# Transformer layer: gated recurrence, attention and top-2 mixture of experts

A Trainium2 kernel in raw Bass, and a series of changes to it. Each change is traced through the code, then its result is given.

The kernel takes 8192 tokens as 64 tiles of 128 and normalises them in eight octets: DVE computes moments, Pool the powers, the scalar engine and Pool each normalise half of `xh`, and PE transposes it into banks 4 to 7. The scalar engine and DVE then split the transposed octets into high and low float16 parts in `HTS`, which feed a gated recurrence. Attention over 16 heads follows, with `QK` and `VA` buffers reused across batches. Each token is then routed to two of eight experts: Pool scatters rows to DRAM, PE runs blocks of 256 rows through the two expert layers, and the results are gathered and combined. Every engine has its own stream, and hand-written semaphores order all reuse of buffers and banks.

## The inputs

The reference program's inputs, by name, type and shape:

~~~text
L0_attn_x: float32 [32, 256, 128]
L0_attn_W_hg: float32 [384, 128]
L0_attn_b_hg: float32 [384]
L0_attn_W_out: float32 [128, 192]
L0_attn_b_out: float32 [128]
L0_attn_h0: float32 [192]
L0_ffn_ln1_g: float32 [128]
L0_ffn_ln1_b: float32 [128]
L0_ffn_ln2_g: float32 [128]
L0_ffn_ln2_b: float32 [128]
L0_ffn_Wq: float32 [128, 128]
L0_ffn_Wk: float32 [128, 128]
L0_ffn_Wv: float32 [128, 128]
L0_ffn_Wo: float32 [128, 128]
L0_ffn_Wg: float32 [128, 8]
L0_ffn_W1: float32 [8, 128, 512]
L0_ffn_b1: float32 [8, 512]
L0_ffn_W2: float32 [8, 512, 128]
L0_ffn_b2: float32 [8, 128]
~~~

## The kernel

This version passes the check below. Parts that the changes do not touch are left out, as marked.

~~~python
from contextlib import ExitStack
import numpy as np
import concourse.bass as bass
from concourse import mybir
ALU = mybir.AluOpType
ACT = mybir.ActivationFunctionType
AX = mybir.AxisListType
F32 = mybir.dt.float32
F16 = mybir.dt.float16
I32 = mybir.dt.int32
U32 = mybir.dt.uint32
P = 128
D = 128
NB, SL = 32, 256
T = NB * SL
NT = T // P
NG = NT // 4
NO = NT // 8
DI = 192
HC = DI // 2
HK = 64
NCH = DI // HK
H, DH = 16, 8
NE, F = 8, 512
FC = F // P
BS = 256
# ... lines 27 to 33 left out
NBLK = BLK0[-1]
HN, HBLK = TILE0[1], BLK0[1]
EPS = 1e-5
MUL = 32.0
BIG = 3.0e38
C_ID = 0
C_TRI = C_ID + P
C_KEY = C_TRI + P
C_END = C_KEY + NE
# ... lines 43 to 51 left out
def layer_kernel(nc, x, w_hg, b_hg, w_out, b_out, h0, g1, be1, g2, be2, wq, wk, wv, wo, wg, w1, b1,
# ... lines 53 to 55 left out
    xs = nc.dram_tensor("expert_in", (NBLK * BS, 2 * D), F16, kind="Internal").ap()
    ys = nc.dram_tensor("expert_out", (NBLK * BS, D), F32, kind="Internal").ap()
    hl_dram = nc.dram_tensor("qk_parts", (NB, P, 4, SL), F16, kind="Internal").ap()
    ctx = ExitStack()
    with ctx:
        def sb(name, shape, dt=F32):
            return ctx.enter_context(nc.sbuf_tensor(name, shape, dt))
        def sem(name):
            return ctx.enter_context(nc.semaphore(name))
        bank = [ctx.enter_context(nc.psum_tensor(f"bank{k}", [P, 512], F32)) for k in range(8)]
# ... lines 66 to 69 left out
        X = sb("X", [P, NT, D])
        HT = sb("HT", [P, T])
        HTS = HT[:, :].bitcast(F16).rearrange("p (c t) -> p c t", c=2)
        MH = HT[:, :].rearrange("p (n d) -> p n d", d=D)
        V32 = MH
        MHL = HT[:, :].bitcast(F16).rearrange("p (n d) -> p n d", d=2 * D)
        Z = sb("Z", [P, NT, D])
# ... lines 77 to 102 left out
        QK = [sb(f"QK{s}", [P, 4, 2, SL], F16) for s in range(4)]
        VA = [sb(f"VA{s}", [P, 16, 64]) for s in range(2)]
        arena = sb("arena", [P, 6976])
        at = [0]
        def view(n, dt=F32):
            words = n if dt == F32 else n // 2
            v = arena[:, at[0]:at[0] + words]
            at[0] += words
            assert at[0] <= 6976
            return v if dt == F32 else v.bitcast(dt)
        def gate_view(k, s):
            return zflat[:, (3 * k + s) * 512:(3 * k + s + 1) * 512]
# ... lines 115 to 118 left out
        bo_hi = zflat[:, 7040:7040 + D // 2].bitcast(F16)
        ot = [view(NCH * 512).rearrange("p (c t) -> p c t", c=NCH) for _ in range(2)]
        zero = view(512)
        at[0] = 0
        hl = [view(2 * 4 * SL, F16).rearrange("p (b c t) -> p b c t", b=2, c=4) for _ in range(2)]
        htg = [view(2 * 512, F16).rearrange("p (c t) -> p c t", c=2) for _ in range(2)]
        at[0] = 0
        PT = [view(512) for _ in range(8)]
        CT = view(512).rearrange("p (a t) -> p a t", a=2)
        nmax = [view(2 * H).rearrange("p (t h) -> p t h", t=2) for _ in range(2)]
        nmt = [view(SL, F16)[0:H, :] for _ in range(2)]
        rden = view(2 * H).rearrange("p (t h) -> p t h", t=2)
        CN = view(2 * D).rearrange("p (t d) -> p t d", t=2)
        CNT = view(SL)
        at[0] = 0
        MT = [view(2 * 512) for _ in range(2)]
        at[0] = 2048
        by_pair = [view(HN * NE) for _ in range(9)]
        by_token = [view(HN) for _ in range(9)]
        w_2, dif = by_token[5:7]
        tot, off, nblk, endb, cnti = (view(NE) for _ in range(5))
        blkc = view(HBLK * NE)[0:1, :].rearrange("p (b e) -> p b e", e=NE)
        blkf = sb("blkf", [1, HBLK])
        blke = sb("blke", [1, NBLK], I32)
        cntn = sb("cntn", [P, NE], I32)
        idx = sb("idx", [P, 2, NT], U32)
        wts = sb("wts", [P, 2, NT])
        at[0] = 0
        XT = [view(2 * BS, F16).rearrange("p (c t) -> p c t", c=2) for _ in range(4)]
        G32 = [view(FC * BS) for _ in range(2)]
        GH = [view(FC * BS, F16) for _ in range(2)]
        GL = [view(FC * BS, F16) for _ in range(2)]
        YB = [view(2 * D).rearrange("p (h d) -> p h d", h=2) for _ in range(2)]
        at[0] = 0
        gat = [Z, MH]
        ob = [view(4 * D).rearrange("p (n d) -> p n d", n=4) for _ in range(2)]
        cmb = view(4 * D).rearrange("p (n d) -> p n d", n=4)
        const_in = sem("const_in")
        hg_in = sem("hg_in")
# ... lines 158 to 160 left out
        more_in = sem("more_in")
        x_in = [sem(f"x_in{k}") for k in range(NO)]
        dve_own = sem("dve_own")
        pool_own = sem("pool_own")
        zero_ready = sem("zero_ready")
        rows_clear = sem("rows_clear")
        ones_ready = sem("ones_ready")
        preset = sem("preset")
        bout_ready = sem("bout_ready")
        whg_ready = sem("whg_ready")
# ... lines 171 to 236 left out
        lg_done = sem("lg_done")
        tot_ready = sem("tot_ready")
        cnt_sum = sem("cnt_sum")
        dif_ready = sem("dif_ready")
        exp6 = sem("exp6")
        idx_ready = sem("idx_ready")
        tab_ready = sem("tab_ready")
        route_done = sem("route_done")
        scattered = [sem(f"scattered{k}") for k in range(2)]
        xt_in = [sem(f"xt_in{k}") for k in range(4)]
        x7_ready = sem("x7_ready")
        hi5_ready = sem("hi5_ready")
        b1_done = sem("b1_done")
        b1_added = sem("b1_added")
        w1_own = sem("w1_own")
        id_ready = sem("id_ready")
        up_done = sem("up_done")
        gelu_done = sem("gelu_done")
        gl_ready = sem("gl_ready")
# ... lines 256 to 264 left out
        NPAR = 24
        LEAD = 26
        def flat(ap):
            return ap.rearrange("p a d -> p (a d)")
        def tiles(buf, i):
            return buf[:, 4 * i:4 * i + 4, :]
        def octet(buf, j):
            return buf[:, 8 * j:8 * j + 8, :]
        def used(eng, sem_, n):
            if not isinstance(n, int) or n >= 1:
                eng.wait_ge(sem_, n)
        def blocks(eng, first, body, second_part=None):
            for b in range(first, 4):
                body(b, b % 4)
            cut = HBLK // 4 - 2
            for r0, r1 in ((1, cut), (cut, NBLK // 4 - 2)) if second_part else ((1, NBLK // 4 - 2),):
                if second_part and r0 == cut:
                    second_part()
                with eng.Fori(r0, r1) as r:
                    for q in range(4):
                        body(4 * r + q, q)
            for b in range(NBLK - 8, NBLK):
                body(b, b % 4)
        def exists(b):
            return not isinstance(b, int) or 0 <= b < NBLK
        block = ctx.enter_context(nc.Block())
        @block.sync
        def _(sp):
            def load_x(j):
                sp.dma_start(octet(X, j), x_tok[:, 8 * j:8 * j + 8, :]).then_inc(x_in[j], 16)
            def par(dst, src):
                sp.dma_start(dst, src, allow_slow_non_contiguous=True).then_inc(params_in, 16)
            def per_channel(h, col, src):
                for c, lo, hi, u, at_ in ((0, 0, 64, 0, 0), (1, 64, 96, 0, 0), (1, 0, 32, 1, 32), (2, 32, 96, 1, 0)):
                    par(col[64 * h + at_:64 * h + at_ + hi - lo, :, c:c + 1], src[lo:hi, u::2])
            def more(dst, src):
                sp.dma_start(dst, src).then_inc(more_in, 16)
            load_x(0)
            sp.dma_start(cst[:, :], const).then_inc(const_in, 16)
# ... lines 304 to 310 left out
            load_x(5)
            sp.wait_ge(preset, 2)
            for r in range(4):
                sp.dma_start(bo32[32 * r:32 * r + 1, :], b_out).then_inc(bout_in, 16)
# ... lines 315 to 326 left out
            more(b2s[:, :, :], b2.rearrange("(a e) d -> a e d", a=1).broadcast_to([P, NE, D]))
            sp.wait_ge(x_in[NO - 1], 16)
            sp.wait_ge(zero_ready, 1)
            rows = NBLK * BS // P
            xz = xs.rearrange("(p r) d -> p (r d)", r=rows)
            for k in range(rows * D // 512):
                sp.dma_start(xz[:, 1024 * k:1024 * k + 1024], zero.bitcast(F16)).then_inc(rows_clear, 16)
            sp.wait_ge(qk_zero, 4)
            for s in range(4):
                sp.dma_start(QK[s][31::32, :, :, :].rearrange("j g c t -> j (g c t)"), const_sel).then_inc(edge_in, 16)
            for i in range(NG):
                sp.wait_ge(hi_ready, i + 1)
# ... lines 339 to 351 left out
            def load_max(n):
                sp.wait_ge(nmt_ready, n + 1)
                sp.dma_start(QK[n % 4][31::32, :, 0, :], nmt[n % 2])\
                  .then_inc(nmt_in[n % 4], 16)
            for n in range(3):
# ... lines 357 to 367 left out
            for n in range(1, NB):
                if n + 2 < NB:
                    load_qk(n + 2)
                load_max(n)
                if n < 2 * NE:
                    load_weight(n - 1)
                if n == 2 * NE - 1:
                    load_weight(n)
            def store_block(b, s):
                sp.wait_ge(yb_ready, b + 1)
                sp.dma_start(ys[bass.ds(b * BS, BS), :].rearrange("(h p) d -> p h d", p=P), YB[s])\
                  .then_inc(yb_out[s], 16)
            def load_block(b, q):
                sp.dma_start_transpose(XT[q], xs[bass.ds(b * BS, BS), :]).then_inc(xt_in[q], 16)
            def blocks_io(b, q):
                if exists(b + 4):
                    sp.wait_ge(up_done, b + 1)
                    load_block(b + 4, q)
                store_block(b, q % 2)
            sp.wait_ge(tab_ready, 2)
            sp.wait_ge(scattered[0], 32 * HN)
            for q in range(4):
                load_block(q, q)
            blocks(sp, 0, blocks_io, second_part=lambda: sp.wait_ge(scattered[1], 32 * (NT - HN)))
            for i in range(NG):
                sp.wait_ge(comb, i + 1)
                sp.dma_start(out_tok[:, 4 * i:4 * i + 4, :], ob[i % 2]).then_inc(o_out[i % 2], 16)
            for s in range(2):
                sp.wait_ge(o_out[s], 16 * NG // 2)
        @block.gpsimd
        def _(pool):
            nc.gpsimd.memset(mhalf[:, :, :], -0.5).then_inc(preset, 1)
            def power(j, ready, done, n):
                pool.wait_ge(ready, j + 1)
                nc.gpsimd.tensor_tensor(rr[j % 2][:, 0:n, :], vv[j % 2][:, 0:n, :], mhalf[:, 0:n, :], ALU.pow)\
                    .then_inc(done, 1)
            def scaled(dst, src, j, n, t):
                return nc.gpsimd.tensor_scalar(dst, src, rr[j % 2][:, n, t:t + 1], nmr[j % 2][:, n, t:t + 1],
                                               ALU.mult, ALU.add)
            def power1(j):
                if j >= 2:
                    pool.wait_ge(tp1, j - 1)
                power(j, norm1, rs1, 1)
            def normed1(j):
                pool.wait_ge(nmr1, j + 1)
                if j >= 2:
                    pool.wait_ge(tp1, j - 1)
                for t in range(4, 8):
                    last = scaled(xh[j % 2][:, t, :], X[:, 8 * j + t, :], j, 0, t)
                last.then_inc(xh1p, 1)
            nc.gpsimd.memset(bo32, 0.0).then_inc(preset, 1)
            nc.gpsimd.memset(zero, 0.0).then_inc(zero_ready, 1)
            nc.gpsimd.memset(bo16[:, :, :], 0.0).then_inc(preset, 1)
            nc.gpsimd.memset(ones16[:, :], 1.0).then_inc(preset, 1)
            pool.wait_ge(preset, 1)
            power1(0)
            for j in range(NO):
                if j + 1 < NO:
                    power1(j + 1)
                normed1(j)
                if j == 2:
                    pool.wait_ge(hg_in, 16)
                    nc.gpsimd.tensor_copy(whg[:, 0, :], whg_in).then_inc(whg_ready, 1)
                if j == 3:
                    pool.wait_ge(whg_ready, 1)
                    nc.gpsimd.tensor_tensor(whg[:, 1, :], whg_in, whg[:, 0, :], ALU.subtract).then_inc(whg_ready, 1)
                if j == 4:
                    pool.wait_ge(bout_in, 64)
                    nc.gpsimd.tensor_copy(bo_hi, bo32).then_inc(pool_own, 1)
                    pool.wait_ge(pool_own, 1)
                    for h in range(2):
                        nc.gpsimd.tensor_copy(bo16[64 * h:64 * h + 1, 0, :], bo_hi[64 * h:64 * h + 1, :])\
                            .then_inc(bout_ready, 1)
                        pool.wait_ge(bout_ready, 2 * h + 1)
                        nc.gpsimd.tensor_tensor(bo16[64 * h + 32:64 * h + 33, 0, :], bo32[64 * h + 32:64 * h + 33, :],
                                                bo_hi[64 * h + 32:64 * h + 33, :], ALU.subtract).then_inc(bout_ready, 1)
                        pool.wait_ge(bout_ready, 2 * h + 2)
                if j == 5:
                    pool.wait_ge(qkv_in, 48)
                    for a in range(2):
                        for gp in range(2):
                            nc.gpsimd.tensor_copy(
                                w3[:, a, :].rearrange("p (j d g) -> p g j d", d=DH, g=4)[:, 2 * gp:2 * gp + 2, :, :],
                                w3_in[:, a, 64 * gp:64 * gp + 64].rearrange("p (j g d) -> p g j d", g=2, d=DH))\
                                .then_inc(w3_perm, 1)
                    nc.gpsimd.tensor_copy(w3[:, 2, :], w3_in[:, 2, :]).then_inc(w3_perm, 1)
            nc.gpsimd.tensor_copy(id16[:, :], ident).then_inc(id_ready, 1)
            for s in range(4):
                nc.gpsimd.memset(QK[s][:, :, :, :].rearrange("p g c t -> p (g c t)"), 0.0).then_inc(qk_zero, 1)
            nc.gpsimd.memset(ones[:, :], 1.0).then_inc(ones_ready, 1)
            for s in range(2):
                nc.gpsimd.memset(VA[s][:, :, :], 0.0).then_inc(pool_own, 1)
            pool.wait_ge(b3_done, 1)
            nc.gpsimd.tensor_scalar(w3[:, :, :], w3[:, :, :], aff[:, 0:1], 1.0, ALU.mult, ALU.mult)\
                .then_inc(pool_own, 1)
            pool.wait_ge(pool_own, 4)
            nc.gpsimd.tensor_copy(w3h[:, :, :], w3[:, :, :]).then_inc(w3_ready, 1)
            for s in range(2):
                for gg in range(2):
                    nc.gpsimd.memset(VA[s][:, :, 48 * gg + DH:48 * gg + DH + 1], 1.0).then_inc(preset, 1)
            pool.wait_ge(w3_ready, 1)
            nc.gpsimd.tensor_tensor(w3l[:, :, :], w3[:, :, :], w3h[:, :, :], ALU.subtract).then_inc(w3_ready, 1)
            pool.wait_ge(preset, 8)
            def power3(j):
                if j >= 2:
                    pool.wait_ge(z_act, 2 * j - 2)
                power(j, norm3, rs3, 2)
            def normed3(i):
                j = i // 2
                pool.wait_ge(nmr3, j + 1)
                if i >= 4:
                    pool.wait_ge(tp3, i - 3)
# ... lines 480 to 485 left out
            power3(0)
            for j in range(NO):
                normed3(2 * j)
                normed3(2 * j + 1)
                if j + 1 < NO:
                    power3(j + 1)
            def expand(b):
                pool.wait_ge(v3_ready, b // 2 + 1)
                if b >= 2:
                    pool.wait_ge(pv_done, 4 * (b - 2) + 4)
                src = V32[:, 2 * b:2 * b + 2, :].rearrange("p k (h e d) -> p (k h) e d", e=2, d=DH)
                dst = VA[b % 2][:, :, :].rearrange("p a c -> p (a c)")
                for gg in range(2):
                    last = nc.gpsimd.tensor_copy(
                        VA[b % 2][:, :, 48 * gg:48 * gg + DH], src[:, :, gg, :])
                    last.then_inc(va_ready, 1)
            def split_weight(k):
# ... lines 503 to 505 left out
                if k < NE:
                    pool.wait_ge(b1_done, k + 1)
                    nc.gpsimd.tensor_scalar(src, src, aff[:, 2:3], 1.0, ALU.mult, ALU.mult).then_inc(w1_own, 1)
                    pool.wait_ge(w1_own, k + 1)
                nc.gpsimd.tensor_copy(whi[:, e, :], src).then_inc(wsplit, 1)
                pool.wait_ge(wsplit, 2 * k + 1)
                nc.gpsimd.tensor_tensor(wlo[:, e, :], src, whi[:, e, :], ALU.subtract).then_inc(wsplit, 1)
            pool.wait_ge(rows_clear, 16 * (NBLK * BS // 512))
            expand(0)
            expand(1)
# ... lines 516 to 520 left out
            def power5(j):
                if j >= 2:
                    pool.wait_ge(xh5a, j - 1)
                power(j, norm5, rs5, 1)
            def lo5(j):
                pool.wait_ge(hi5_ready, j + 1)
                nc.gpsimd.tensor_tensor(octet(MHL, j)[:, :, D:2 * D], xh[j % 2][:, :, :], octet(MHL, j)[:, :, 0:D],
                                        ALU.subtract).then_inc(mh_ready, 1)
            def norm5_step(j, first):
                power5(j)
                if j > first:
                    lo5(j - 1)
                nc.gpsimd.tensor_tensor(octet(X, j), octet(X, j), octet(Z, j), ALU.add).then_inc(base_ready, 1)
            def scatter(n, k):
                pool.indirect_dma_start(xs, bass.IndirectOffsetOnAxis(idx[:, k, n:n + 1], 0),
                                        MHL[:, n, :], None).then_inc(scattered[n // HN], 16)
            for j in range(OCT0[1]):
                norm5_step(j, 0)
# ... lines 539 to 552 left out
            lo5(NO - 1)
            pool.wait_ge(mh_ready, NO)
            pool.wait_ge(idx_ready, 2)
            for n in range(HN, NT):
                for k in range(2):
                    ahead = 2 * (n - HN) + k - 8
                    if ahead >= 0:
                        pool.wait_ge(down_done, ahead * (HBLK - 10) // (2 * (NT - HN) - 8) + 1)
                    scatter(n, k)
            pool.wait_ge(base_ready, NO)
            pool.wait_ge(scattered[0], 32 * HN)
            pool.wait_ge(scattered[1], 32 * (NT - HN))
            for part in range(2):
                for s in range(2):
                    pool.wait_ge(yb_out[s], 8 * BLK0[part + 1])
                for n in range(TILE0[part], TILE0[part + 1]):
                    done = gat_in[1 + (n - HN) // 4 if part else 0]
                    for k in range(2):
                        if part == 0:
                            pool.wait_ge(down_done, HBLK + (2 * n + k) * (HBLK - 2) // (2 * HN) + 1)
                        pool.indirect_dma_start(gat[k][:, n, :], None, ys[0:BS * BLK0[part + 1], :],
                                                bass.IndirectOffsetOnAxis(idx[:, k, n:n + 1], 0))\
                            .then_inc(done, 16)
        @block.scalar
        def _(act):
            def copy(dst, src):
                return nc.scalar.activation(dst, src, ACT.Copy)
            def normed1(j):
                act.wait_ge(nmr1, j + 1)
                if j >= 2:
                    act.wait_ge(tp1, j - 1)
                for t in range(4):
                    last = nc.scalar.activation(xh[j % 2][:, t, :], X[:, 8 * j + t, :], ACT.Identity,
                                                bias=nmr[j % 2][:, 0, t:t + 1], scale=rr[j % 2][:, 0, t:t + 1])
                last.then_inc(xh1a, 1)
            def hi1(j):
                act.wait_ge(tp1, j + 1)
                for h in range(2):
                    last = copy(HTS[:, 0, 1024 * j + 512 * h:1024 * j + 512 * h + 512], bank[4 + 2 * (j % 2) + h][:, :])
                last.then_inc(xt_hi, 1)
            for j in range(NO):
                if j >= 1:
                    hi1(j - 1)
                normed1(j)
            hi1(NO - 1)
            act.wait_ge(b3_done, 1)
            copy(bqkv[:, :], bank[3][:, 0:3]).then_inc(b3_ready, 1)
            act.wait_ge(bias_ready, 1)
            nc.scalar.activation(h0g[:, :], h0s[:, :], ACT.Sigmoid).then_inc(h0_sig, 1)
            def gates(u):
                s, c, k = u % 3, u % NCH, u % 2
                H_, G_ = bank[2 * k][:, :], bank[2 * k + 1][:, :]
                if u >= 3:
# ... lines 606 to 610 left out
                nc.scalar.activation(ag[s], G_, ACT.Sigmoid, bias=bh2[:, 1, c:c + 1], scale=-1.0).then_inc(sig_g, 1)
            for u in range(NCH * NO):
                gates(u)
            def zed(i):
# ... lines 615 to 621 left out
            def hi3(i):
                act.wait_ge(tp3, i + 1)
                if i >= 2:
                    act.wait_ge(qkv_done, i - 1)
                copy(htg[i % 2][:, 0, :], bank[6 + i % 2][:, :]).then_inc(ht_hi, 1)
            def parts3(i):
                s = i % 2
# ... lines 629 to 644 left out
            def exp_step(t):
                act.wait_ge(st_done, t + 1)
                if t >= 8:
                    act.wait_ge(pv_done, t // 4 - 1)
                nc.scalar.activation(PT[t % 8], bank[2 + t % 2][:, :], ACT.Exp, scale=DH ** -0.5)\
                    .then_inc(exp_done, 1)
            def max_evac(n):
                act.wait_ge(nmt_done, n + 1)
                if n >= 2:
                    act.wait_ge(nmt_in[(n - 2) % 4], 16 * ((n - 2) // 4 + 1))
                nc.scalar.activation(nmt[n % 2], bank[7][0:H, 0:SL], ACT.Copy, scale=1.0 / MUL)\
                    .then_inc(nmt_ready, 1)
            def ctx_evac(b):
                act.wait_ge(pv_done, 4 * b + 4)
                if b:
                    act.wait_ge(ctt_done, b)
                copy(CT, bank[4 + b % 2][:, :].rearrange("p (a t) -> p a t", a=2)).then_inc(ct_ready, 1)
            def cnt_evac(b):
                act.wait_ge(cnt_done, b + 1)
                nc.scalar.activation(CNT, bank[6][:, 0:SL], ACT.Identity, bias=bqkv[:, 2:3]).then_inc(cnt_ready, 1)
# ... lines 665 to 692 left out
            def rows5(j):
                act.wait_ge(xh5a, j + 1)
                act.wait_ge(xh5d, j + 1)
                copy(octet(MHL, j)[:, :, 0:D], xh[j % 2][:, :, :]).then_inc(hi5_ready, 1)
            for part in range(2):
                if part:
# ... lines 699 to 701 left out
                    normed5(j)
                    if j > OCT0[part]:
                        evac5(j - 1)
                    rows5(j)
                evac5(OCT0[part + 1] - 1)
                act.wait_ge(dif_ready, part + 1)
                n = TILE0[part + 1] - TILE0[part]
                nc.scalar.activation(w_2[:, 0:n], dif[:, 0:n], ACT.Exp).then_inc(exp6, 1)
            act.wait_ge(tab_ready, 2)
            def gelu(b, s):
                e = act.value_load(blke[0:1, bass.ds(b, 1)], min_val=0, max_val=NE - 1)
                act.wait_ge(up_done, b + 1)
                used(act, gl_ready, b - 1)
                for c in range(FC):
                    last = nc.scalar.activation(G32[s][:, BS * c:BS * c + BS],
                                                bank[2 + 2 * s + c // 2][:, BS * (c % 2):BS * (c % 2) + BS],
                                                ACT.Gelu_apprx_tanh, bias=b1s[:, bass.ds(e * FC + c, 1)])
                last.then_inc(gelu_done, 1)
            def experts(b, q):
                if exists(b + 2):
                    gelu(b + 2, q % 2)
            blocks(act, -2, experts)
        @block.vector
        def _(dve):
            V = nc.vector
            count = [0]
            def own(ins):
                ins.then_inc(dve_own, 1)
                count[0] += 1
            def settled():
                dve.wait_ge(dve_own, count[0])
            def stats(j, buf):
                for t in range(8):
                    last = V.bn_stats(mom[:, t, :], buf[:, 8 * j + t, :])
                own(last)
                settled()
            def moments(j, done, second=False):
                s = j % 2
                V.tensor_tensor(ssum[:, :], mom[:, :, 1], mom[:, :, 4], ALU.add)
# ... lines 741 to 751 left out
            def offsets(j, rs, done, n=1):
                s = j % 2
                dve.wait_ge(rs, j + 1)
                for r in range(n):
                    last = V.scalar_tensor_tensor(nmr[s][:, r, :], mean[s][:, :], -1.0, rr[s][:, r, :],
                                                  ALU.mult, ALU.mult)
                last.then_inc(done, 1)
            def moments1(j):
                dve.wait_ge(x_in[j], 16)
                stats(j, X)
                moments(j, norm1)
            def lo1(j):
                dve.wait_ge(xt_hi, j + 1)
                for h in range(2):
                    t = slice(1024 * j + 512 * h, 1024 * j + 512 * h + 512)
                    last = V.scalar_tensor_tensor(HTS[:, 1, t], HTS[:, 0, t], -1.0, bank[4 + 2 * (j % 2) + h][:, :],
                                                  ALU.mult, ALU.add)
                last.then_inc(xt_lo, 1)
            moments1(0)
            for j in range(NO):
                if j + 1 < NO:
                    moments1(j + 1)
                offsets(j, rs1, nmr1)
                if j >= 1:
                    lo1(j - 1)
                if j == NO - 1:
                    dve.wait_ge(params_in, 16 * NPAR)
                    V.tensor_scalar(bh2[:, 0, :], bhg[:, 0, :], 0.5, None, ALU.add)
                    V.tensor_scalar(bh2[:, 1, :], bhg[:, 1, :], -1.0, None, ALU.mult).then_inc(bias_ready, 1)
            lo1(NO - 1)
            dve.wait_ge(h0_sig, 1)
            dve.wait_ge(bias_ready, 1)
            own(V.scalar_tensor_tensor(h0g[:, :], h0s[:, :], 0.5, h0g[:, :], ALU.add, ALU.max))
            settled()
            def values(u):
                s, c = u % 3, u % NCH
                dve.wait_ge(sig_h, u + 1)
                V.scalar_tensor_tensor(gv[s], bank[2 * (u % 2)][:, :], bh2[:, 0, c:c + 1], sh[s], ALU.add, ALU.max)\
                    .then_inc(g_ready, 1)
            def product(u):
                s = u % 3
                dve.wait_ge(g_ready, u + 1)
                dve.wait_ge(sig_g, u + 1)
                V.tensor_tensor(zg[s], zg[s], gv[s], ALU.mult).then_inc(v_ready, 1)
# ... lines 796 to 804 left out
            def add_y(j):
                dve.wait_ge(y_done, j + 1)
                for h in range(2):
                    x = tiles(X, 2 * j + h)
                    V.tensor_tensor(x, bank[4 + 2 * (j % 2) + h][:, :].rearrange("p (n d) -> p n d", d=D),
                                    x, ALU.add).then_inc(x1_ready, 1)
# ... lines 811 to 819 left out
            def lo3(i):
                dve.wait_ge(ht_hi, i + 1)
                V.scalar_tensor_tensor(htg[i % 2][:, 1, :], htg[i % 2][:, 0, :], -1.0, bank[6 + i % 2][:, :],
                                       ALU.mult, ALU.add).then_inc(ht_lo, 1)
# ... lines 824 to 831 left out
            def moments3(j):
                dve.wait_ge(x1_ready, 2 * j + 2)
                stats(j, X)
                moments(j, norm3, True)
# ... lines 836 to 860 left out
            def b1_add(k):
                dve.wait_ge(b1_done, k + 1)
                dve.wait_ge(more_in, 48)
                V.tensor_tensor(b1s[:, FC * k:FC * k + FC], b1s[:, FC * k:FC * k + FC],
                                bank[7][:, 256 + FC * k:256 + FC * k + FC], ALU.add).then_inc(b1_added, 1)
            def ctx_norm(b):
                dve.wait_ge(ctt_done, b + 1)
                src = bank[6][:, :].rearrange("p (t h r) -> p t h r", t=2, r=16)
                V.reciprocal(rden, src[:, :, :, DH]).then_inc(den_ready, 1)
                dve.wait_ge(den_ready, b + 1)
                if b:
                    dve.wait_ge(cnt_done, b)
                V.tensor_tensor(CN.rearrange("p t (h d) -> p t h d", d=DH), src[:, :, :, 0:DH],
                                rden[:, :, :, None].broadcast_to([P, 2, H, DH]), ALU.mult).then_inc(cn_ready, 1)
            def ctx_add(b):
                dve.wait_ge(wo_done, b + 1)
                z2 = Z[:, 2 * b:2 * b + 2, :]
                V.tensor_tensor(z2, bank[7][:, 0:2 * D].rearrange("p (n d) -> p n d", d=D), z2, ALU.add)\
                    .then_inc(x3_ready, 1)
# ... lines 880 to 892 left out
            def moments5(j):
                dve.wait_ge(x3_ready, 4 * j + 4)
                stats(j, Z)
                moments(j, norm5)
# ... lines 897 to 906 left out
            def step(ins):
                own(ins)
                settled()
            def by_tile(v):
                return v.rearrange("p (n e) -> p n e", e=NE)
            def by_expert(v):
                return v.rearrange("p (e n) -> p e n", e=NE)
            def route(part):
# ... lines 915 to 919 left out
                def over_e(v):
                    return v[:, :, None].broadcast_to([P, nt, NE])
                keys = cst[:, None, C_KEY:C_KEY + NE].broadcast_to([P, nt, NE])
                dve.wait_ge(lg_done, OCT0[part + 1])
                dve.wait_ge(ones_ready, 1)
                dve.wait_ge(more_in, 48)
                step(V.tensor_copy(lg, bank[0][:, NE * TILE0[part]:NE * TILE0[part + 1]]))
# ... lines 927 to 955 left out
                step(V.tensor_reduce(blkf[:, 0:nb], blkc[:, 0:nb, :], AX.X, ALU.add))
                V.tensor_scalar(blke[:, of_blocks], blkf[:, 0:nb], float(NE - 1), None, ALU.min).then_inc(tab_ready, 1)
                dve.wait_ge(exp6, part + 1)
                step(V.tensor_scalar(w_1, w_2, 1.0, None, ALU.add))
# ... lines 960 to 972 left out
            def split(b, s):
                dve.wait_ge(gelu_done, b + 1)
                used(dve, down_done, b - 1)
                V.tensor_copy(GH[s], G32[s]).then_inc(gh_own, 1)
                dve.wait_ge(gh_own, b + 1)
                V.tensor_tensor(GL[s], G32[s], GH[s], ALU.subtract).then_inc(gl_ready, 1)
            def y_out(b, s):
                e = dve.value_load(blke[0:1, bass.ds(b, 1)], min_val=0, max_val=NE - 1)
                dve.wait_ge(down_done, b + 1)
                used(dve, yb_out[s], 8 * (b - s))
                V.tensor_tensor(YB[s], bank[6 + s][:, 0:2 * D].rearrange("p (h d) -> p h d", d=D),
                                b2s[:, bass.ds(e, 1), :].broadcast_to([P, 2, D]), ALU.add).then_inc(yb_ready, 1)
            def experts(b, q):
                if exists(b + 1):
                    split(b + 1, (q + 1) % 2)
                if exists(b - 1):
                    y_out(b - 1, (q + 1) % 2)
            blocks(dve, -1, experts)
            y_out(NBLK - 1, 1)
            dve.wait_ge(base_ready, NO)
            for i in range(NG):
                if i < GRP0[1]:
                    dve.wait_ge(gat_in[0], 32 * HN)
                else:
                    dve.wait_ge(gat_in[1 + i - GRP0[1]], 32 * 4)
# ... lines 998 to 1012 left out
        def _(pe):
            def mm(dst, lhsT, rhs, start=True, stop=True):
                return nc.tensor.matmul(dst, lhsT, rhs, start=start, stop=stop)
            def transposes(bk, src, t0):
                for t in range(4):
                    last = nc.tensor.transpose(bk[:, P * t:P * t + P], src[:, t0 + t, :], ident)
                return last
            pe.wait_ge(const_in, 16)
            for j in range(NO):
                pe.wait_ge(xh1a, j + 1)
                if j >= 2:
                    pe.wait_ge(xt_lo, j - 1)
                transposes(bank[4 + 2 * (j % 2)], xh[j % 2], 0)
                pe.wait_ge(xh1p, j + 1)
                transposes(bank[5 + 2 * (j % 2)], xh[j % 2], 4).then_inc(tp1, 1)
            pe.wait_ge(w3_perm, 5)
            pe.wait_ge(params_in, 16 * NPAR)
# ... lines 1030 to 1033 left out
            pe.wait_ge(bout_ready, 4)
            pe.wait_ge(preset, 4)
            def hidden_gate(u):
                s, c, j = u % 2, u % NCH, u // NCH
# ... lines 1038 to 1072 left out
            def tp3_step(i):
                pe.wait_ge(xh3, i + 1)
                if i >= 2:
                    pe.wait_ge(ht_lo, i - 1)
                transposes(bank[6 + i % 2], xh[i // 2 % 2], 4 * (i % 2)).then_inc(tp3, 1)
# ... lines 1078 to 1099 left out
            def st_half(t, kt):
                n, g, j = t // 16, t // 4 % 4, t % 4
                k = QK[n % 4][32 * j:32 * j + 32, g, :, :]
                return mm(bank[2 + t % 2][:, SL * kt:SL * kt + SL], k[:, 1, P * kt:P * kt + P], k[:, 0, :])
            def s_half(u, qt):
                n, g, j = u // 16, u // 4 % 4, u % 4
                k = QK[n % 4][32 * j:32 * j + 31, g, :, :]
                return mm(bank[u % 2][:, SL * qt:SL * qt + SL], k[:, 0, P * qt:P * qt + P], k[:, 1, :])
            def st_waits(t):
                if t % 16 == 0:
                    n = t // 16
                    pe.wait_ge(nmt_in[n % 4], 16 * (n // 4 + 1))
                if t >= 2:
                    pe.wait_ge(exp_done, t - 1)
            def s_waits(u):
                if u % 16 == 0:
                    n = u // 16
                    pe.wait_ge(qk_in[n % 4], 48 * (n // 4 + 1))
                if u >= 2:
                    pe.wait_ge(max_done, u - 1)
# ... lines 1120 to 1157 left out
            def b1_shift(k):
                pe.wait_ge(wst_in[k % 2], 16 * (k // 2 + 1))
                pe.wait_ge(x3_ready, k + 1)
                for c in range(FC):
                    last = mm(bank[7][:, 256 + FC * k + c:256 + FC * k + c + 1], wst[k % 2][:, P * c:P * c + P],
                              aff[:, 3:4])
                last.then_inc(b1_done, 1)
# ... lines 1165 to 1173 left out
            def ctx_n(b):
                pe.wait_ge(cn_ready, b + 1)
                for qt in range(2):
                    last = nc.tensor.transpose(bank[6][:, P * qt:P * qt + P], CN[:, qt, :], ident)
                last.then_inc(cnt_done, 1)
            def ctx_o(b, more):
                pe.wait_ge(cnt_ready, b + 1)
                if more:
                    pe.wait_ge(nmt_ready, b + 3)
                for qt in range(2):
                    last = mm(bank[7][:, P * qt:P * qt + P], CNT[:, P * qt:P * qt + P], wos[:, :])
                last.then_inc(wo_done, 1)
# ... lines 1186 to 1212 left out
            def tp5_step(j):
                if j >= 2:
                    pe.wait_ge(mt_ready, j - 1)
                pe.wait_ge(xh5a, j + 1)
                transposes(bank[4 + 2 * (j % 2)], xh[j % 2], 0)
                pe.wait_ge(xh5d, j + 1)
                transposes(bank[5 + 2 * (j % 2)], xh[j % 2], 4).then_inc(tp5, 1)
            def logits(j):
                pe.wait_ge(mt_ready, j + 1)
                for t in range(8):
                    last = mm(bank[0][:, NE * (8 * j + t):NE * (8 * j + t) + NE], MT[j % 2][:, P * t:P * t + P], wgs[:, :])
                last.then_inc(lg_done, 1)
            for part in range(2):
# ... lines 1226 to 1232 left out
                    tp5_step(j)
                    if j > OCT0[part]:
                        logits(j - 1)
                logits(OCT0[part + 1] - 1)
                pe.wait_ge(tot_ready, part + 1)
                mm(bank[1][:, 0:NE], ones[:, 0:P], tot)
                mm(bank[2][:, 0:NE], cst[:, C_TRI:C_TRI + P], tot).then_inc(cnt_sum, 1)
            pe.wait_ge(tab_ready, 2)
            pe.wait_ge(wsplit, 4 * NE)
            def expert_of(b):
                return pe.value_load(blke[0:1, bass.ds(b, 1)], min_val=0, max_val=NE - 1)
            def part(w, e, c):
                return w[:, bass.ds(e, 1), P * c:P * c + P].rearrange("p a f -> p (a f)")
            def up(b, q):
                s = q % 2
                e = expert_of(b)
                pe.wait_ge(xt_in[q], 4 * (b - q) + 16)
                used(pe, gelu_done, b - 1)
                for c in range(FC):
                    dst = bank[2 + 2 * s + c // 2][:, BS * (c % 2):BS * (c % 2) + BS]
                    mm(dst, part(w1h, e, c), XT[q][:, 0, :], stop=False)
                    mm(dst, part(w1h, e, c), XT[q][:, 1, :], start=False, stop=False)
                    last = mm(dst, part(w1l, e, c), XT[q][:, 0, :], start=False)
                last.then_inc(up_done, 1)
            def down(b, s):
                e = expert_of(b)
                pe.wait_ge(gl_ready, b + 1)
                used(pe, yb_ready, b - 1)
                for h in range(2):
                    dst = bank[6 + s][:, P * h:P * h + P]
                    for c in range(FC):
                        x = slice(BS * c + P * h, BS * c + P * h + P)
                        mm(dst, GH[s][:, x], part(w2h, e, c), start=c == 0, stop=False)
                        mm(dst, GH[s][:, x], part(w2l, e, c), start=False, stop=False)
                        last = mm(dst, GL[s][:, x], part(w2h, e, c), start=False, stop=c == FC - 1)
                last.then_inc(down_done, 1)
            def experts(b, q):
                if exists(b + 2):
                    up(b + 2, (q + 2) % 4)
                if exists(b):
                    down(b, q % 2)
            blocks(pe, -2, experts)
def kernel(**inputs):
    import concourse.bacc as bacc
    from concourse.bass_utils import run_bass_kernel_spmd
    a = {k: np.asarray(v) for k, v in inputs.items()}
    const, const_sel, const_blk = constants()
    arrays = {
        "x": a["L0_attn_x"],
        "w_hg": a["L0_attn_W_hg"].T,
        "b_hg": a["L0_attn_b_hg"].reshape(4, HC).T,
        "w_out": a["L0_attn_W_out"].T,
        "b_out": a["L0_attn_b_out"].reshape(1, D),
        "h0": a["L0_attn_h0"].reshape(2, HC).T,
        "g1": a["L0_ffn_ln1_g"].reshape(D, 1),
        "be1": a["L0_ffn_ln1_b"].reshape(D, 1),
        "g2": a["L0_ffn_ln2_g"].reshape(D, 1),
        "be2": a["L0_ffn_ln2_b"].reshape(D, 1),
        "wq": a["L0_ffn_Wq"],
        "wk": a["L0_ffn_Wk"],
        "wv": a["L0_ffn_Wv"],
        "wo": a["L0_ffn_Wo"],
        "wg": a["L0_ffn_Wg"],
        "w1": a["L0_ffn_W1"],
        "b1": a["L0_ffn_b1"].reshape(NE, FC, P).transpose(2, 0, 1).reshape(P, NE * FC),
        "w2": a["L0_ffn_W2"],
        "b2": a["L0_ffn_b2"],
        "const": const,
        "const_sel": const_sel,
        "const_blk": const_blk,
    }
    arrays = {k: np.ascontiguousarray(v) for k, v in arrays.items()}
    nc = bacc.Bacc("TRN2", target_bir_lowering=False, num_devices=1)
    args = [nc.dram_tensor(k, v.shape, mybir.dt.from_np(v.dtype), kind="ExternalInput").ap()
            for k, v in arrays.items()]
    args.append(nc.dram_tensor("out", (NB, SL, D), F32, kind="ExternalOutput").ap())
    layer_kernel(nc, *args)
    return run_bass_kernel_spmd(nc, [arrays], core_ids=[0]).results[0]["out"]
~~~

## The check

Each version is built for the chip and then run in the instruction-level simulator with its race detector on. The run must end, and the outputs must be finite and agree with the reference within bounds. A version can fail by a data race (a PSUM bank conflict among them), a semaphore race, a deadlock, NaN or inf, wrong values, a read of memory that it has not written, or a refusal by the build. The simulator fills memory that was never written with NaN and refuses most reads of bytes that still belong to an earlier tile.

## Change 1, to the kernel above

~~~diff
--- before.py
+++ after.py
@@ -419,7 +419,16 @@
             nc.gpsimd.memset(zero, 0.0).then_inc(zero_ready, 1)
             nc.gpsimd.memset(bo16[:, :, :], 0.0).then_inc(preset, 1)
             nc.gpsimd.memset(ones16[:, :], 1.0).then_inc(preset, 1)
-            pool.wait_ge(preset, 1)
+            for s in range(2):
+                nc.gpsimd.memset(VA[s][:, :, :], 0.0).then_inc(pool_own, 1)
+            nc.gpsimd.memset(ones[:, :], 1.0).then_inc(ones_ready, 1)
+            for s in range(2):
+                nc.gpsimd.memset(QK[s][:, :, :, :].rearrange("p g c t -> p (g c t)"), 0.0).then_inc(qk_zero, 1)
+            pool.wait_ge(pool_own, 2)
+            for s in range(2):
+                for gg in range(2):
+                    nc.gpsimd.memset(VA[s][:, :, 48 * gg + DH:48 * gg + DH + 1], 1.0).then_inc(preset, 1)
+            pool.wait_ge(preset, 8)
             power1(0)
             for j in range(NO):
                 if j + 1 < NO:
@@ -434,7 +443,7 @@
                 if j == 4:
                     pool.wait_ge(bout_in, 64)
                     nc.gpsimd.tensor_copy(bo_hi, bo32).then_inc(pool_own, 1)
-                    pool.wait_ge(pool_own, 1)
+                    pool.wait_ge(pool_own, 3)
                     for h in range(2):
                         nc.gpsimd.tensor_copy(bo16[64 * h:64 * h + 1, 0, :], bo_hi[64 * h:64 * h + 1, :])\
                             .then_inc(bout_ready, 1)
@@ -452,11 +461,6 @@
                                 .then_inc(w3_perm, 1)
                     nc.gpsimd.tensor_copy(w3[:, 2, :], w3_in[:, 2, :]).then_inc(w3_perm, 1)
             nc.gpsimd.tensor_copy(id16[:, :], ident).then_inc(id_ready, 1)
-            for s in range(4):
-                nc.gpsimd.memset(QK[s][:, :, :, :].rearrange("p g c t -> p (g c t)"), 0.0).then_inc(qk_zero, 1)
-            nc.gpsimd.memset(ones[:, :], 1.0).then_inc(ones_ready, 1)
-            for s in range(2):
-                nc.gpsimd.memset(VA[s][:, :, :], 0.0).then_inc(pool_own, 1)
             pool.wait_ge(b3_done, 1)
             nc.gpsimd.tensor_scalar(w3[:, :, :], w3[:, :, :], aff[:, 0:1], 1.0, ALU.mult, ALU.mult)\
                 .then_inc(pool_own, 1)
@@ -590,10 +594,16 @@
                 for h in range(2):
                     last = copy(HTS[:, 0, 1024 * j + 512 * h:1024 * j + 512 * h + 512], bank[4 + 2 * (j % 2) + h][:, :])
                 last.then_inc(xt_hi, 1)
+            act.wait_ge(zero_ready, 1)
+            for s in range(2, 4):
+                qk = QK[s][:, :, :, :].rearrange("p g c t -> p (g c t)")
+                for k in range(4):
+                    last = copy(qk[:, 512 * k:512 * k + 512], zero)
+                last.then_inc(qk_zero, 1)
             for j in range(NO):
+                normed1(j)
                 if j >= 1:
                     hi1(j - 1)
-                normed1(j)
             hi1(NO - 1)
             act.wait_ge(b3_done, 1)
             copy(bqkv[:, :], bank[3][:, 0:3]).then_inc(b3_ready, 1)
~~~

The change moves the zeroing of VA, QK[0] and QK[1] and the fill of ones ahead of power1(0), writes VA's ones columns there too, zeroes QK[2] and QK[3] on the scalar engine, and swaps normed1 and hi1. Two things are to be checked: whether qk_zero at 4 covers all four QK buffers, and whether every write to VA's ones columns is ordered before PE reads them.

Pool's early loop zeroes QK[0] and QK[1] with one `qk_zero` increment each, and its later loop over four buffers is gone. The scalar engine waits for `zero_ready`, then fills QK[2] and QK[3] with four copies of 512, which cover 4 × 2 × 256 = 2048 elements. Its queue is strict FIFO and the fourth copy carries the increment. Four is now the total, so SP's wait needs all four buffers.

Pool waits for `pool_own` at 2 between zeroing VA and writing its ones columns, and for `preset` at 8 after them. `bo_hi` then makes `pool_own` 3 and the scaled `w3` makes it 4, as the two waits ask.

The later memsets write 1.0 again, and the `preset` wait behind them is already met. `expand` orders them: its copies follow on Pool and raise `va_ready`. The Trainium skill, page "GPSIMD Engine Reference", states that each core finishes its share before the next instruction and that completion needs all eight cores. `expand` itself writes columns 0–7 and 48–55, never 8 or 56.

The swap of `normed1` and `hi1` closes no circle: `lo1(j - 2)`, ahead of `offsets(j)` on DVE, needs `hi1(j - 2)`, which is still issued before `normed1(j)`.

Verdict: it passes the check.

Result: the version passed the check.

## Change 2, on top of change 1

~~~diff
--- before.py
+++ after.py
@@ -466,12 +466,8 @@
                 .then_inc(pool_own, 1)
             pool.wait_ge(pool_own, 4)
             nc.gpsimd.tensor_copy(w3h[:, :, :], w3[:, :, :]).then_inc(w3_ready, 1)
-            for s in range(2):
-                for gg in range(2):
-                    nc.gpsimd.memset(VA[s][:, :, 48 * gg + DH:48 * gg + DH + 1], 1.0).then_inc(preset, 1)
             pool.wait_ge(w3_ready, 1)
             nc.gpsimd.tensor_tensor(w3l[:, :, :], w3[:, :, :], w3h[:, :, :], ALU.subtract).then_inc(w3_ready, 1)
-            pool.wait_ge(preset, 8)
             def power3(j):
                 if j >= 2:
                     pool.wait_ge(z_act, 2 * j - 2)
~~~

The change removes the later memsets of VA's ones columns and the pool.wait_ge(preset, 8) that followed, leaving the early copies of both. Two things are to be checked: whether VA's ones columns keep 1.0 from the early memsets until PE reads them, and whether every remaining wait on preset is met by the increments that are left.

In the version it starts from, Pool zeroes both VA buffers once, ahead of `power1(0)`, and waits for `pool_own` at 2. Only then does it write 1.0 into column `48 * gg + DH`, which is column 8 for gg = 0 and column 56 for gg = 1. The remaining printed writer of VA is `expand`, whose copies cover `48 * gg:48 * gg + DH`, columns 0–7 and 48–55. Nothing zeroes VA again, so columns 8 and 56 keep the early 1.0. Pool waits for these four memsets itself, long before `expand` raises `va_ready`.

The increments of `preset` left are one each from `mhalf`, `bo32`, `bo16` and `ones16`, then four from the early ones columns, which makes 8. SP waits for 2, PE for 4, and Pool for 8 ahead of `power1(0)`. The first two are met by the same memsets in the same order, and Pool's own by memsets it issued just before.

The removed wait asked for 8 and was already met, so it held nothing back. `pool.wait_ge(w3_ready, 1)` still separates the copy into `w3h` from the subtraction that reads it.

Verdict: it passes the check.

Result: the version passed the check.

## Change 3, on top of change 1

~~~diff
--- before.py
+++ after.py
@@ -406,7 +406,8 @@
                                                ALU.mult, ALU.add)
             def power1(j):
                 if j >= 2:
-                    pool.wait_ge(tp1, j - 1)
+                    pool.wait_ge(xh1a, j - 1)
+                    pool.wait_ge(xh1p, j - 1)
                 power(j, norm1, rs1, 1)
             def normed1(j):
                 pool.wait_ge(nmr1, j + 1)
@@ -778,16 +779,18 @@
                                                   ALU.mult, ALU.add)
                 last.then_inc(xt_lo, 1)
             moments1(0)
+            moments1(1)
             for j in range(NO):
-                if j + 1 < NO:
-                    moments1(j + 1)
                 offsets(j, rs1, nmr1)
-                if j >= 1:
-                    lo1(j - 1)
-                if j == NO - 1:
+                if j >= 2:
+                    lo1(j - 2)
+                if j + 2 < NO:
+                    moments1(j + 2)
+                if j == NO - 2:
                     dve.wait_ge(params_in, 16 * NPAR)
                     V.tensor_scalar(bh2[:, 0, :], bhg[:, 0, :], 0.5, None, ALU.add)
                     V.tensor_scalar(bh2[:, 1, :], bhg[:, 1, :], -1.0, None, ALU.mult).then_inc(bias_ready, 1)
+            lo1(NO - 2)
             lo1(NO - 1)
             dve.wait_ge(h0_sig, 1)
             dve.wait_ge(bias_ready, 1)
~~~

The change makes power1 wait on xh1a and xh1p in place of tp1, and reorders the vector loop so that moments1 runs two octets ahead and lo1 two behind. Two things are to be checked: whether vv, mean, rr and nmr are rewritten only after all their readers two octets back, and whether the new order leaves no circular wait through xt_hi, xt_lo and tp1.

`power1(j)` reads vv[j % 2] and writes rr[j % 2]. Octet j - 2 read that rr in `offsets(j - 2)` and in both engines' `normed1(j - 2)`. The latter raise `xh1a` and `xh1p` to j - 1, both awaited, and each first waited for `nmr1` from `offsets(j - 2)`. `offsets(j)` rewrites nmr[j % 2] after `rs1` at j + 1, hence behind the same counts. `moments1(j + 2)` follows `offsets(j)` on DVE: that `rs1` wait shows vv[j % 2] read by `power1(j)`, and `settled()` in `stats` waits out DVE's own read of mean[j % 2]. All four buffers are covered.

PE's octet j waits for `xt_lo` at j - 1, from `lo1(j - 2)`. That needs `hi1(j - 2)`, which the scalar engine issues before `normed1(j)` and which itself waits only for octet j - 2 to be transposed. Ahead of `lo1(j - 2)`, `offsets(j)` needs `power1(j)`, which needs `moments1(j)`, already issued, and the normalised halves of octet j - 2. Every wait points at a lower octet or an earlier statement. `lo1` runs for 0 to 5 in the loop and 6 and 7 after it, once each.

Verdict: it passes the check.

Result: the version passed the check.

## Change 4, on top of change 2

~~~diff
--- before.py
+++ after.py
@@ -406,7 +406,8 @@
                                                ALU.mult, ALU.add)
             def power1(j):
                 if j >= 2:
-                    pool.wait_ge(tp1, j - 1)
+                    pool.wait_ge(xh1a, j - 1)
+                    pool.wait_ge(xh1p, j - 1)
                 power(j, norm1, rs1, 1)
             def normed1(j):
                 pool.wait_ge(nmr1, j + 1)
@@ -784,6 +785,7 @@
                     dve.wait_ge(params_in, 16 * NPAR)
                     V.tensor_scalar(bh2[:, 0, :], bhg[:, 0, :], 0.5, None, ALU.add)
                     V.tensor_scalar(bh2[:, 1, :], bhg[:, 1, :], -1.0, None, ALU.mult).then_inc(bias_ready, 1)
+            lo1(NO - 2)
             lo1(NO - 1)
             dve.wait_ge(h0_sig, 1)
             dve.wait_ge(bias_ready, 1)
~~~

The change makes power1 wait on xh1a and xh1p in place of tp1, and adds a call lo1(NO - 2) before lo1(NO - 1) after the vector loop. Two things are to be checked: whether rr[j % 2] is rewritten only after every reader of octet j - 2 has finished, and whether xt_lo reaches each awaited count only after the matching part of HTS is written.

`power1(j)` now writes rr[j % 2] behind `xh1a` and `xh1p` at j - 1. The first counts the scalar engine's `normed1(j - 2)` and the second Pool's own. DVE's `offsets(j - 2)` also reads that buffer, but it raises `nmr1` to j - 1, for which both halves waited. All three readers of octet j - 2 are finished, so this place holds.

With NO = 8, the loop of the version it starts from runs `lo1(j - 1)` for j = 1 to 7, octets 0 to 6. The added `lo1(NO - 2)` is a second `lo1(6)`. Both calls write `HTS[:, 1, t]` for columns 6144 to 7167. Between them DVE waits only for `params_in`, and the second call's wait for `xt_hi` at 7 is already met. No wait on `dve_own` or `xt_lo` confirms the first call's writes, so the second call writes HT again with nothing ordering the two.

`xt_lo` also climbs to 9. Its eighth increment comes from the repeated `lo1(6)`, so 8 no longer means that octet 7 is written. The repeated write precedes that increment, so the race is met first.

Verdict: it fails with a data race.

Result: the version failed with a data race.

~~~text
RaceCondition: Single-core race (core 0)
WRITE(HT) without proper synchronization with prior op WRITE(HT) which is DVE instruction #141, but this WRITE is only synchronized with DVE instructions through #140.
Prior Instruction I-5333 : DVE TensorScalarPtr wait:S[xt_hi]>=7 out=[dt.float16@HT_set+14336:[[16384, 128], [1, 512]]] in=[dt.float16@HT_set+6144:[[16384, 128], [1, 512]], -1, dt.float32@bank4_set:[[512, 128], [1, 512]]] op0=AluOpType.mult reverse0=False op1=AluOpType.add reverse1=False apply_transpose=False is_tensor_scalar_addr=False is_scalar_tensor_tensor=True is_tensor_tensor_scan=False negate_second_output=False 
[cut]
~~~

## Change 5, on top of change 3

~~~diff
--- before.py
+++ after.py
@@ -407,7 +407,6 @@
             def power1(j):
                 if j >= 2:
                     pool.wait_ge(xh1a, j - 1)
-                    pool.wait_ge(xh1p, j - 1)
                 power(j, norm1, rs1, 1)
             def normed1(j):
                 pool.wait_ge(nmr1, j + 1)
@@ -467,12 +466,8 @@
                 .then_inc(pool_own, 1)
             pool.wait_ge(pool_own, 4)
             nc.gpsimd.tensor_copy(w3h[:, :, :], w3[:, :, :]).then_inc(w3_ready, 1)
-            for s in range(2):
-                for gg in range(2):
-                    nc.gpsimd.memset(VA[s][:, :, 48 * gg + DH:48 * gg + DH + 1], 1.0).then_inc(preset, 1)
             pool.wait_ge(w3_ready, 1)
             nc.gpsimd.tensor_tensor(w3l[:, :, :], w3[:, :, :], w3h[:, :, :], ALU.subtract).then_inc(w3_ready, 1)
-            pool.wait_ge(preset, 8)
             def power3(j):
                 if j >= 2:
                     pool.wait_ge(z_act, 2 * j - 2)
~~~

The change drops the xh1p wait from power1, and removes the later memsets of VA's ones columns with the pool.wait_ge(preset, 8) after them. Two things are to be checked: whether rr[j % 2] and nmr[j % 2] are rewritten only after gpsimd's normed1(j - 2) has read them, and whether VA's ones columns hold 1.0 when PE reads them.

Pool's order is `power1(0)`, `power1(1)`, `normed1(0)`, `power1(2)`. `normed1(0)` reads rr[0] and nmr[0] as per-partition scalars for t = 4 to 7, and `power1(2)` writes rr[0]. It now waits for `xh1a` at 1, raised by the scalar engine's half, and for `norm1` at 3. DVE raises the latter in `moments1(2)`, which follows `offsets(0)` and so depends on no Pool instruction past `power1(0)`. Neither wait covers an instruction of Pool's `normed1(0)`, so the write to rr[0] is unordered behind those reads. nmr[0] is safe: `offsets(2)` rewrites it after `rs1` at 3, the completion of `power1(2)`.

By the Trainium skill, page "GPSIMD Engine Reference", each core finishes its share of an instruction before the next, and reads and write share partitions here. A chip would keep the values, but the check demands a semaphore.

VA is zeroed before `pool.wait_ge(pool_own, 2)`, its ones columns are written before `pool.wait_ge(preset, 8)`, and `expand` touches columns 0–7 and 48–55 only. That place holds, and the race on rr[0] remains.

Verdict: it fails with a data race.

Result: the version failed with a data race.

~~~text
RaceCondition: Single-core race (core 0)
WRITE(rr0) without proper synchronization with prior op READ(rr0) which is Pool instruction #22, but this WRITE is only synchronized with Pool instructions through #20.
Prior Instruction I-724 :  PL TensorScalarPtr wait:S[nmr1]>=1 out=[dt.float32@xh0_set+512:[[1024, 128], [1, 128]]] in=[dt.float32@X_set+512:[[8192, 128], [1, 128]], dt.float32@rr0_set+4:[[16, 128], [1, 1]], dt.float32@nmr0_set+4:[[16, 128], [1, 1]]] op0=AluOpType.mult reverse0=False op1=AluOpType.add reverse1=False apply_transpose=False is_tensor_scalar_addr=False is_scalar_tensor_tensor=False is_tensor_tensor_scan=False negate_second_output=False 
[cut]
~~~

## Change 6, on top of change 3

~~~diff
--- before.py
+++ after.py
@@ -467,12 +467,8 @@
                 .then_inc(pool_own, 1)
             pool.wait_ge(pool_own, 4)
             nc.gpsimd.tensor_copy(w3h[:, :, :], w3[:, :, :]).then_inc(w3_ready, 1)
-            for s in range(2):
-                for gg in range(2):
-                    nc.gpsimd.memset(VA[s][:, :, 48 * gg + DH:48 * gg + DH + 1], 1.0).then_inc(preset, 1)
             pool.wait_ge(w3_ready, 1)
             nc.gpsimd.tensor_tensor(w3l[:, :, :], w3[:, :, :], w3h[:, :, :], ALU.subtract).then_inc(w3_ready, 1)
-            pool.wait_ge(preset, 8)
             def power3(j):
                 if j >= 2:
                     pool.wait_ge(z_act, 2 * j - 2)
~~~

The change removes the later memsets that set VA's ones columns to 1.0 and the pool.wait_ge(preset, 8) that followed them. Two things are to be checked: whether nothing overwrites VA's ones columns between the early memsets and PE's reads, and whether those memsets are known complete before va_ready lets PE read VA.

The zeroing of both VA buffers stands once in the version it starts from, ahead of `power1(0)`, and `pool.wait_ge(pool_own, 2)` separates it from the memsets of 1.0. Those fill column 8 (gg = 0) and column 56 (gg = 1) of each buffer. After them the only printed writer of VA is `expand`, whose destination `48 * gg:48 * gg + DH` is columns 0–7 and 48–55. No byte of columns 8 and 56 is written again, so the removed memsets only repeated a value already there.

The four early memsets raise `preset` from 4 to 8, since `mhalf`, `bo32`, `bo16` and `ones16` gave the first four. `pool.wait_ge(preset, 8)` ahead of `power1(0)` makes Pool wait for their completion before it issues anything further. `expand` comes after both octet loops, so each `va_ready` increment comes from an instruction that Pool issued after that wait.

The removed wait asked for the same 8 and was met before it was reached. SP's wait for 2 and PE's for 4 rest on the first four memsets, which stay in place.

Verdict: it passes the check.

Result: the version passed the check.
